# A change to a kernel

A Trainium2 kernel in raw Bass. Each change is traced through the code before it is run; then its result is given, and at the end why.

## The inputs

From the reference program:

~~~python
kernel_name = 'mk_xattn_ffn_d1_seqx_r8_934b3d'
~~~

The reference program's inputs, by name, type and shape:

~~~text
x: float32 [64, 64, 128]
ctx_1024: float32 [64, 64, 128]
L0_xattn_Wq: float32 [128, 128]
L0_xattn_bq: float32 [128]
L0_xattn_Wk: float32 [128, 128]
L0_xattn_bk: float32 [128]
L0_xattn_Wv: float32 [128, 128]
L0_xattn_bv: float32 [128]
L0_xattn_Wo: float32 [128, 128]
L0_xattn_bo: float32 [128]
L0_ffn_shared_w1: float32 [256, 128]
L0_ffn_shared_w2: float32 [128, 256]
L0_ffn_expert_w1: float32 [8, 256, 128]
L0_ffn_expert_w2: float32 [8, 128, 256]
L0_ffn_router_w: float32 [8, 128]
L0_ffn_ln_gamma: float32 [128]
L0_ffn_ln_beta: float32 [128]
~~~

## The kernel

This version passes the check below. Parts that the changes do not touch are left out, as marked.

~~~python
from contextlib import ExitStack
import concourse.bass as bass
from concourse import mybir
ALU = mybir.AluOpType
ACT = mybir.ActivationFunctionType
X = mybir.AxisListType.X
F32 = mybir.dt.float32
F16 = mybir.dt.float16
BF16 = mybir.dt.bfloat16
I32 = mybir.dt.int32
P = 128
D = 128
S = 64
HEADS, HD = 16, 8
QUADS = HEADS // 4
TILE = 128
CH = 256
NB = CH // S
EXPERTS = 8
FE = 256
BLOCKS = EXPERTS + 1
LN_EPS = 1e-5
VW = HD + 1
LNE = 4.1588830833596715
ROW = 2 * D + 4
GATE, TOKEN = 2 * D, 2 * D + 1
def block_program(nc, x, ctx_in, Wq, bq, Wk, bk, Wv, bv, Wo, bo, sw1, sw2, ew1, ew2, rw, gamma, beta, out):
    TOKENS = x.shape[0]
    NCH = TOKENS // CH
    NT = TOKENS // TILE
    SLOTS = -(-((TOKENS + EXPERTS * (TILE - 1)) // TILE) // 8) * 8
    STEPS = SLOTS // 2
    ROWBUFS = 6
    assert (STEPS - 8) % ROWBUFS == 0
    NOWHERE = float(2 * TOKENS)
    SCALE = float(HD) ** -0.5
    W_LOADS = 7
    qk_dram = nc.dram_tensor("qk_terms", (NCH, 2, 4, 4, 32, CH), F16).ap()
    by_expert = nc.dram_tensor("rows_by_expert", (EXPERTS * TOKENS, ROW), F32).ap()
    with ExitStack() as stack:
        def sb(name, shape, dt=F32):
            return stack.enter_context(nc.sbuf_tensor(name, shape, dt))
        def sem(name):
            return stack.enter_context(nc.semaphore(name))
        ident = sb("ident", [P, P])
        identb = sb("identb", [P, P], BF16)
        identh = sb("identh", [P, P], F16)
        w_in = sb("w_in", [P, 4, P])
        wT = sb("wT", [P, 3, P])
        woT = sb("woT", [64, 2, P])
        b_col = sb("b_col", [P, 2])
        bv_col = sb("bv_col", [64, 2])
        bo_row = sb("bo_row", [P, D])
        b_row = sb("b_row", [P, D])
        ln_col = sb("ln_col", [P, 2])
        rw_in = sb("rw_in", [EXPERTS, D])
        rwT = sb("rwT", [D, EXPERTS])
        w1_in = sb("w1_in", [P, BLOCKS, 2, D])
        w2_in = sb("w2_in", [P, BLOCKS, FE])
        sign1 = sb("sign1", [P, BLOCKS, 2, D], F16)
        sign2 = sb("sign2", [P, BLOCKS, FE], F16)
        low1 = sb("low1", [P, 2, D], F16)
        low2 = sb("low2", [P, FE], F16)
        s1 = sb("s1", [P, BLOCKS * 2])
        s1h = sb("s1h", [P, BLOCKS * 2])
        s1n = sb("s1n", [P, BLOCKS * 2])
        s2 = sb("s2", [P, BLOCKS])
        s2h = sb("s2h", [P, BLOCKS])
        s2n = sb("s2n", [P, BLOCKS])
        s2_row = sb("s2_row", [P, BLOCKS, D])
        t1 = sb("t1", [P, BLOCKS, 2, P], F16)
        t2 = sb("t2", [P, BLOCKS, 2, D])
        zeros = sb("zeros", [P, ROW])
        lne = sb("lne", [P, 1])
        x_in = sb("x_in", [P, 2, 2, D])
        c_in = sb("c_in", [P, 2, 2, D])
        x_res = sb("x_res", [P, 2, 2, D])
        stats = sb("stats", [P, 2, 6])
        mv = sb("mv", [P, 2, 2, 2])
        veps = sb("veps", [P, 2, 2])
        rstd = sb("rstd", [P, 2, 2])
        negmean = sb("negmean", [P, 2, 2])
# ... lines 83 to 122 left out
        before = sb("before", [P, P], BF16)
# ... lines 124 to 146 left out
        sl_row = sb("sl_row", [P, SLOTS])
        sl_v1 = sb("sl_v1", [P, SLOTS])
        sl_v2 = sb("sl_v2", [P, SLOTS])
        valid = sb("valid", [P, SLOTS])
        sl_ec = sb("sl_ec", [P, SLOTS])
        sl_base = sb("sl_base", [P, SLOTS])
        tab = sb("tab", [1, 2, SLOTS], I32)
        in_rows = sb("in_rows", [P, ROWBUFS, 2, ROW])
        h32 = sb("h32", [P, 2, CH])
        h_hi = sb("h_hi", [P, 2, CH], F16)
        h_lo = sb("h_lo", [P, 2, CH], F16)
        g32 = sb("g32", [P, 2, 2, 2, CH])
        sh_out = sb("sh_out", [P, 2, 2, D])
        ex_out = sb("ex_out", [P, 2, 2, D])
        o_sum = sb("o_sum", [P, 2, D])
        o_rows = sb("o_rows", [P, 2, 2, D])
        o_idx_f = sb("o_idx_f", [P, 2])
        o_idx = sb("o_idx", [P, 2, 2], I32)
        banks = [stack.enter_context(nc.psum_tensor(f"bank{i}", [P, 512], F32)) for i in range(8)]
        A = banks[0:2]
        ST = banks[2:4]
        AV = banks[4]
        M0, M1, M2 = banks[5:8]
        XT = (banks[0], banks[7])
        F1 = ((banks[1], banks[2]), (banks[3], banks[4]))
        YY = (banks[5], banks[6])
        mats_loaded = sem("mats_loaded")
# ... lines 174 to 184 left out
        out_stored = [sem("out_stored0"), sem("out_stored1")]
# ... lines 186 to 193 left out
        t_turned = sem("t_turned")
        t_kept = sem("t_kept")
# ... lines 196 to 241 left out
        h_chain = sem("h_chain")
        o_chain = sem("o_chain")
        pchain = sem("pchain")
        counts_done = sem("counts_done")
        tab_done = sem("tab_done")
        h_turned = sem("h_turned")
        h32_done = sem("h32_done")
        h_done = sem("h_done")
        f1_done = sem("f1_done")
        g32_done = sem("g32_done")
        f2_done = sem("f2_done")
        parts_done = sem("parts_done")
        sum_done = sem("sum_done")
        o_done = sem("o_done")
        EARLY, LATE = (3, NCH - 5), NCH + 2
        def chunks(eng, body):
            for c in range(EARLY[0]):
                body(c, c % 2, c)
            with eng.Fori(EARLY[0], EARLY[1] - 1, 2) as c:
                body(c, 1, EARLY[0])
                body(c + 1, 0, EARLY[0] + 1)
            for c in range(EARLY[1], LATE):
                body(c, c % 2, c)
        def twos(c, r, shift):
            return (c + (shift + 2 - (r + shift) % 2)) * 8
        def carry_waits(eng):
            eng.sem_inc(carried, 1)
        def v_sums(hp):
            return M1[64 * hp:64 * hp + 64, 0:CH].rearrange("p (bq pp d) -> p bq pp d", pp=2, d=HD)
        def v_part(t, r, hp, lo=0, hi=HD):
            return t[64 * hp:64 * hp + 64, r].rearrange("p b (q hp) pp d -> p hp (b q) pp d", hp=2)[:, hp, :, :, lo:hi]
        def has(j):
            return 0 <= j < NCH
        def steps(eng, body):
            for u in range(4):
                body(u, u % ROWBUFS, u)
            with eng.Fori(4, STEPS - 4 - (ROWBUFS - 1), ROWBUFS) as u:
                for j in range(ROWBUFS):
                    body(u + j, (4 + j) % ROWBUFS, 4 + j)
            for u in range(STEPS - 4, STEPS):
                body(u, u % ROWBUFS, u)
# ... lines 283 to 286 left out
        def _(sp):
            def load_xc(c, r):
                sp.dma_start(x_in[:, r], x_v[c]).then_inc(xc_loaded[r], 16)
                sp.dma_start(c_in[:, r], c_v[c]).then_inc(xc_loaded[r], 16)
            def load_ffn_weights():
                sp.dma_start(w1_in[:, 0], sw1.rearrange("(c f) d -> f c d", f=P)).then_inc(ffn_w_loaded[0], 16)
                sp.dma_start(w2_in[:, 0], sw2).then_inc(ffn_w_loaded[0], 16)
                for half in range(2):
                    e = 4 * half
                    sp.dma_start(w1_in[:, 1 + e:5 + e].rearrange("p e c d -> p (e c) d"),
                                 ew1[e:e + 4].rearrange("e (c f) d -> f (e c) d", f=P)).then_inc(ffn_w_loaded[1 + half], 16)
                    sp.dma_start(w2_in[:, 1 + e:5 + e], ew2[e:e + 4].rearrange("e d f -> d e f")).then_inc(ffn_w_loaded[1 + half], 16)
            load_xc(0, 0)
            for i, w in enumerate((Wq, Wk, Wv)):
# ... lines 301 to 305 left out
            with nc.allow_non_contiguous_dma(reason="512 bytes of biases"):
                for i, b in enumerate((bq, bk)):
                    for m in range(4):
                        sp.dma_start(b_col[32 * m:32 * m + 32, i:i + 1],
                                     b.rearrange("(q m d) -> m d q", m=4, d=HD)[m].unsqueeze(2)).then_inc(b_qk_loaded, 16)
                load_xc(1, 1)
                load_ffn_weights()
# ... lines 313 to 318 left out
            def store_terms(c, r):
                sp.wait_ge(qk_lo_done, (c + 1) * 2)
                for qk in range(2):
                    for t in range(4):
                        part = t % 2 if qk == 0 else t // 2
                        sp.dma_start(qk_dram[c, qk, :, t], qk_hl[:, r, qk, part, :]).then_inc(terms_stored[r], 16)
# ... lines 325 to 333 left out
            def load_res(c, r, used):
                if used:
                    sp.wait_ge(x2_done, c - 1)
                sp.dma_start(x_res[:, r], x_v[c]).then_inc(res_loaded[r], 16)
# ... lines 338 to 350 left out
            def clear_regions():
                for e in range(EXPERTS):
                    sp.dma_start(by_expert[e * TOKENS:e * TOKENS + TILE], zeros[:, :]).then_inc(region_cleared, 16)
            def body(c, r, k):
                if k == 0:
                    clear_regions()
                if has(k):
                    load_res(c, r, k >= 2)
                if has(k + 3):
                    if has(k + 5):
                        sp.wait_ge(xc_turned, c + 4)
                        load_xc(c + 5, 1 - r)
                if has(k + 2):
                    load_terms(c + 2, r, True)
                if has(k + 3):
                    store_terms(c + 3, 1 - r)
# ... lines 367 to 370 left out
            def body(u, m, k):
                if k >= 2:
                    sp.wait_ge(h_turned, u - 1)
                    carry_waits(sp)
                sp.wait_ge(rows_free, u + 1)
                carry_waits(sp)
                for i in range(2):
                    row = sp.value_load(tab[0:1, 0, bass.ds(u * 2 + i, 1)], min_val=0, max_val=EXPERTS * TOKENS - TILE)
                    sp.dma_start(in_rows[:, m, i, :], by_expert[bass.ds(row, TILE), :]).then_inc(rows_loaded[m % 2], 16)
# ... lines 380 to 383 left out
        def _(pool):
            n = [0]
            def then(ins):
                n[0] += 1
                ins.then_inc(pchain, 1)
                pool.wait_ge(pchain, n[0])
# ... lines 390 to 412 left out
            def x_scale(c, r, k):
                pool.wait_ge(stats_done, c + 1)
                if k >= 2:
                    pool.wait_ge(xn_ready, c - 1)
                nc.gpsimd.tensor_tensor(rstd[:, r], veps[:, r], minus_half[:, :], ALU.pow).then_inc(rstd_done, 1)
                pool.wait_ge(rstd_done, c * 2 + 1)
                nc.gpsimd.tensor_tensor(nmr[:, r], negmean[:, r], rstd[:, r], ALU.mult).then_inc(rstd_done, 1)
            for c in range(2):
                x_scale(c, c, c)
            nc.gpsimd.memset(k_t[:, 0], 0.0)
            nc.gpsimd.memset(k_t[:, 1], 0.0).then_inc(k_zeroed, 1)
            for c in range(2, 4):
                x_scale(c, c % 2, c)
            pool.wait_ge(bo_ready, 1)
            def e_low(T, i, k):
                pool.wait_ge(e32_done, T * 2 + 2)
                if k >= 2:
                    pool.wait_ge(av_done, T - 1)
                hi, lo = (t[:, i, 1].rearrange("p a b c -> p (a b c)") for t in (e_hi, e_lo))
                nc.gpsimd.tensor_tensor(lo, e32[:, 1].rearrange("p a b c -> p (a b c)"), hi,
                                        ALU.subtract).then_inc(e_lo_done[1], 1)
            def scale2(c, k):
                pool.wait_ge(stats2_done, c + 1)
                if k >= 1:
                    pool.wait_ge(n2_done, c * 2)
                nc.gpsimd.tensor_tensor(rstd2[:, :], w2var[:, :], minus_half[:, :], ALU.pow).then_inc(rstd2_done, 1)
                pool.wait_ge(rstd2_done, c * 2 + 1)
                nc.gpsimd.tensor_tensor(nmr2[:, :], negmean2[:, :], rstd2[:, :], ALU.mult).then_inc(rstd2_done, 1)
            def scatter(c, r, k):
                pool.wait_ge(dest_done, c + 1)
                if k == 0:
                    pool.wait_ge(region_cleared, EXPERTS * 16)
                pool.wait_ge(row_done, c + 1)
                carry_waits(pool)
                for i in range(2):
                    nc.gpsimd.indirect_dma_start(by_expert, bass.IndirectOffsetOnAxis(ap=dest[:, r, i:i + 1], axis=0),
                                                 rows[:, r, i, :], None).then_inc(scattered[r], 16)
            def body(c, r, k):
                if has(k - 1):
                    pool.wait_ge(res_loaded[1 - r], twos(c, r, -1))
                    nc.gpsimd.tensor_tensor(x_res[:, 1 - r], x_res[:, 1 - r], b_row[:, :].unsqueeze(1).to_broadcast([P, 2, D]),
                                            ALU.add).then_inc(res_ready, 1)
                if has(k):
                    e_low(c * 2, 0, 2 * k)
                if has(k + 4):
                    x_scale(c + 4, r, k + 4)
                if has(k):
                    e_low(c * 2 + 1, 1, 2 * k + 1)
                if has(k - 1):
                    scale2(c - 1, k - 1)
                if has(k - 2):
                    scatter(c - 2, r, k - 2)
            chunks(pool, body)
            def add_and_store(u, m, k):
                r = m % 2
                pool.wait_ge(parts_done, u + 1)
                if k >= 1:
                    pool.wait_ge(o_done, u)
                nc.gpsimd.tensor_tensor(o_sum[:], sh_out[:, r], ex_out[:, r], ALU.add).then_inc(sum_done, 1)
                pool.wait_ge(sum_done, u + 1)
                if k >= 2:
                    pool.wait_ge(out_stored[r], twos(u, r, -2) * 2)
                nc.gpsimd.tensor_tensor(o_rows[:, r], o_sum[:], in_rows[:, m, :, D:2 * D], ALU.add).then_inc(o_done, 1)
                pool.wait_ge(o_done, u + 1)
                pool.sem_inc(rows_free, 1)
                for i in range(2):
                    nc.gpsimd.indirect_dma_start(out, bass.IndirectOffsetOnAxis(ap=o_idx[:, r, i:i + 1], axis=0),
                                                 o_rows[:, r, i, :], None, bounds_check=TOKENS - 1,
                                                 oob_is_err=False).then_inc(out_stored[r], 16)
            pool.sem_inc(rows_free, ROWBUFS)
            steps(pool, add_and_store)
        @block.tensor
        def _(pe):
            mm, tr = nc.tensor.matmul, nc.tensor.transpose
            pe.wait_ge(mats_loaded, 6 * 16)
            pe.wait_ge(consts, 1)
            for i in range(3):
                tr(A[0][:, i * P:(i + 1) * P], w_in[:, i, :], ident[:, :])
            tr(A[0][:, 3 * P:3 * P + EXPERTS], rw_in[:, :], ident[0:EXPERTS, 0:EXPERTS])
            for p in range(2):
                last = tr(A[1][0:64, p * P:(p + 1) * P], w_in[:, 3, 64 * p:64 * p + 64], ident[:, :])
            last.then_inc(w_turned, 1)
            def turn_xc(c, r, k):
                pe.wait_ge(xn_ready, c + 1)
                pe.wait_ge(xc_loaded[r], twos(c, r, 0) * 2)
                if k >= 5:
                    pe.wait_ge(x2_done, c - 4)
# ... lines 500 to 504 left out
            def proj_q(c, r):
                pe.wait_ge(xcT_ready, c + 1)
                mm(M0[:, 0:CH], wT[:, 0, :], xcT[:, r, 0:2, :], start=True, stop=True).then_inc(q_proj, 1)
            def proj_k(c, r, before_it):
                before_it()
                mm(M1[:, 0:CH], wT[:, 1, :], xcT[:, r, 2:4, :], start=True, stop=True).then_inc(k_proj, 1)
            def proj_v(c, r, before_it):
                before_it()
# ... lines 513 to 531 left out
            def turn_negmax(T, i, before_it):
                pe.wait_ge(max_done, T * 2 + 2)
                before_it()
                tr(M2[:, :].bitcast(BF16)[:, 0:P], negmax[:, i, :], identb[:, :]).then_inc(negmax_turned, 1)
            def scores_st(T, r, i, k):
                pe.wait_ge(negmaxT_ready, T + 1)
# ... lines 538 to 580 left out
            def turn_n2(c, r, before_it):
                pe.wait_ge(n2_done, (c + 1) * 2)
                before_it()
                for i in range(2):
                    last = tr(M1[:, i * P:(i + 1) * P], rows[:, r, i, 0:D], ident[:, :])
                last.then_inc(n2_turned, 1)
# ... lines 587 to 622 left out
            def body(c, r, k):
                if has(k):
                    scores_st(c * 2, r, 0, k)
                    scores_a(c * 2 + 1, r, 1, None)
                if has(k - 1):
                    attend(c * 2 - 1, 1 - r, 1, k - 1 + 1)
                if has(k + 1):
                    proj_v(c + 1, 1 - r, lambda: pe.wait_ge(attnT_ready, c - 1) if has(k - 2)
                           else pe.wait_ge(qk_lo_done, (c + 3) * 2))
                if has(k + 3):
                    if k < 2:
                        pe.wait_ge(qk_lo_done, (c + 3) * 2 - 1)
                    turn_xc(c + 3, 1 - r, k + 3)
                if has(k):
                    turn_negmax(c * 2 + 1, 1, lambda: pe.wait_ge(dest_done, c - 2) if has(k - 3)
                                else pe.wait_ge(negmaxT_ready, c * 2 + 1))
                if has(k + 3):
                    proj_q(c + 3, 1 - r)
                if has(k - 2):
                    turn_n2(c - 2, r, lambda: pe.wait_ge(v_lo_done, (c + 2) * 2) if has(k + 1)
                            else pe.wait_ge(attnT_ready, c - 1))
                if has(k):
                    scores_st(c * 2 + 1, r, 1, k + 1)
                if has(k + 3):
                    proj_k(c + 3, 1 - r, lambda: pe.wait_ge(hT_ready, c - 1) if has(k - 2)
                           else pe.wait_ge(v_lo_done, (c + 2) * 2))
                if has(k - 2):
                    route(c - 2, lambda: pe.wait_ge(negmaxT_ready, c * 2 + 2) if has(k)
                          else pe.wait_ge(dest_done, c - 2))
                if has(k):
                    attend(c * 2, r, 0, k)
                if has(k + 1):
                    scores_a(c * 2 + 2, 1 - r, 0, twos(c, r, 1) * 5)
                if has(k - 1):
                    turn_attn(c - 1, 1 - r, lambda: pe.wait_ge(qk_lo_done, (c + 4) * 2) if has(k + 3)
                              else pe.wait_ge(hT_ready, c - 1) if has(k - 2)
                              else pe.wait_ge(v_lo_done, (c + 2) * 2))
                if has(k + 1):
                    turn_negmax(c * 2 + 2, 0, lambda: pe.wait_ge(shifted_done, c - 1) if has(k - 2)
                                else pe.wait_ge(negmaxT_ready, c * 2 + 2))
                if has(k - 1):
                    proj_o(c - 1, lambda: pe.wait_ge(qk_lo_done, (c + 4) * 2 - 1) if has(k + 3)
                           else pe.wait_ge(x2_done, c - 1))
                if has(k - 2):
                    count(c - 2, k, lambda: pe.wait_ge(negmaxT_ready, c * 2 + 3) if has(k + 1)
                          else pe.wait_ge(shifted_done, c - 1))
            chunks(pe, body)
            pe.wait_ge(seen_done, NCH)
            pe.wait_ge(dest_done, NCH)
            mm(M2[:, 0:EXPERTS], ones_b[:, :], seen[:, :], start=True, stop=True).then_inc(counts_done, 1)
            pe.wait_ge(signs, 1)
            pe.wait_ge(max_done, NT * 2)
            pe.wait_ge(e32_done, NT * 2)
            pe.wait_ge(attn_done, NT * 2)
            places = [A[0], A[1], ST[0], ST[1], AV]
            for n in range(4 * BLOCKS):
                e, c = (n % (2 * BLOCKS)) // 2, n % 2
                src = sign1[:, e, c, :] if n < 2 * BLOCKS else sign2[:, e, c * P:(c + 1) * P]
                last = tr(places[n // 8][:, :].bitcast(F16)[:, (n % 8) * P:(n % 8 + 1) * P], src, identh[:, :])
                if n % 8 == 7 or n == 4 * BLOCKS - 1:
                    last.then_inc(t_turned, 1)
            pe.wait_ge(t_kept, 3)
            for e in range(BLOCKS):
                last = mm(places[e // 4][:, (e % 4) * D:(e % 4 + 1) * D], s2[:, e:e + 1].to_broadcast([P, P]), ident[:, :],
                          start=True, stop=True, skip_group_check=True)
            last.then_inc(t_turned, 1)
            pe.wait_ge(t_kept, 6)
            def experts_of(u):
                return [pe.value_load(tab[0:1, 1, bass.ds(u * 2 + i, 1)], min_val=0, max_val=EXPERTS - 1) for i in range(2)]
            def turn_h(u, m, k):
                r = m % 2
                pe.wait_ge(rows_loaded[m % 2], twos(u, m % 2, 0) * 2)
                if k >= 2:
                    pe.wait_ge(h32_done, u - 1)
                for i in range(2):
                    last = tr(XT[r][:, i * TILE:(i + 1) * TILE], in_rows[:, m, i, 0:D], ident[:, :])
                last.then_inc(h_turned, 1)
            def layer1(u, r, k, experts):
                pe.wait_ge(h_done, u + 1)
                if k >= 2:
                    pe.wait_ge(g32_done, u * 2 - 2)
                for c in range(2):
                    for n, h in enumerate((h_hi, h_lo)):
                        last = mm(F1[r][0][:, c * CH:(c + 1) * CH], t1[:, 0, c, :], h[:, r, :], start=(n == 0), stop=(n == 1))
                last.then_inc(f1_done, 1)
                for i, e in enumerate(experts):
                    for c in range(2):
                        for n, h in enumerate((h_hi, h_lo)):
                            last = mm(F1[r][1][:, c * CH + i * TILE:c * CH + (i + 1) * TILE],
                                      t1[:, bass.ds(e + 1, 1), c, :].rearrange("p a b -> p (a b)"),
                                      h[:, r, i * TILE:(i + 1) * TILE], start=(n == 0), stop=(n == 1))
                last.then_inc(f1_done, 1)
            def layer2(u, r, k, experts):
                if k >= 2:
                    pe.wait_ge(parts_done, u - 1)
                for w in range(2):
                    pe.wait_ge(g32_done, u * 2 + 1 + w)
                    for i, e in enumerate(experts):
                        o = YY[r][:, (2 * w + i) * D:(2 * w + i + 1) * D]
                        for c in range(2):
                            wt = t2[:, 0, c, :] if w == 0 else t2[:, bass.ds(e + 1, 1), c, :].rearrange("p a b -> p (a b)")
                            last = mm(o, g32[:, r, w, c, i * TILE:(i + 1) * TILE], wt, start=(c == 0), stop=(c == 1))
                last.then_inc(f2_done, 1)
            def body(u, m, k):
                r = m % 2
                if k + 1 < STEPS:
                    turn_h(u + 1, (m + 1) % ROWBUFS, k + 1)
                if k in (4, STEPS - 4):
                    loaded[1 - r] = experts_of(u - 1)
                loaded[r] = experts_of(u)
                layer1(u, r, k, loaded[r])
                if k >= 1:
                    layer2(u - 1, 1 - r, k - 1, loaded[1 - r])
# ... lines 736 to 741 left out
        def _(act):
# ... lines 743 to 751 left out
            fn(rwT[:, :], A[0][:, 3 * P:3 * P + EXPERTS], ACT.Copy)
            fn(woT[:, :, :], A[1][0:64, 0:2 * P].rearrange("p (a b) -> p a b", a=2), ACT.Copy).then_inc(w_kept, 1)
            def normalise(c, r, k):
                act.wait_ge(rstd_done, (c + 1) * 2)
                if k >= 2:
                    act.wait_ge(xc_turned, c - 1)
                for i in range(2):
                    last = fn(xn[:, r, i, :], x_in[:, r, i, :], ACT.Identity, bias=nmr[:, r, i:i + 1], scale=rstd[:, r, i:i + 1])
                last.then_inc(xn_ready, 1)
            def keep_xcT(c, r, k):
                act.wait_ge(xc_turned, c + 1)
                if k >= 2:
                    act.wait_ge(v_proj, c - 1)
                fn(xcT[:, r], M0[:, 0:512].rearrange("p (a b) -> p a b", a=4), ACT.Copy).then_inc(xcT_ready, 1)
            def q_hi(c, r, k):
                act.wait_ge(q_proj, c + 1)
                if k == 0:
                    act.wait_ge(b_qk_loaded, 8 * 16)
                if k >= 2:
                    act.wait_ge(terms_stored[r], twos(c, r, -2) * 8)
                fn(qk_hl[:, r, 0, 0, :], M0[:, 0:CH], ACT.Identity, bias=b_col[:, 0:1]).then_inc(qk_hi_done, 1)
            def k_hi(c, r):
                act.wait_ge(k_proj, c + 1)
                fn(qk_hl[:, r, 1, 0, :], M1[:, 0:CH], ACT.Identity, bias=b_col[:, 1:2]).then_inc(qk_hi_done, 1)
            def keep_v_hi(c, r, k):
                act.wait_ge(v_proj, c + 1)
                if k >= 2:
                    act.wait_ge(av_done, (c - 1) * 2)
                for hp in range(2):
                    fn(v_part(v_hi, r, hp), v_sums(hp), ACT.Copy).then_inc(v_hi_done, 1)
            def keep_negmaxT(T, i, k):
                act.wait_ge(negmax_turned, T + 1)
                if k >= 1:
                    act.wait_ge(st_done, (T - 1) * 2)
                fn(negmaxT[:, i, :], M2[:, :].bitcast(BF16)[:, 0:P], ACT.Copy).then_inc(negmaxT_ready, 1)
# ... lines 787 to 795 left out
            def keep_attnT(c):
                act.wait_ge(attn_turned, c + 1)
                fn(attnT[:].rearrange("p a b c -> p b a c"), M1[0:64, :].rearrange("p (b a c) -> p b a c", b=NB, a=2), ACT.Copy).then_inc(attnT_ready, 1)
            def keep_hT(c):
                act.wait_ge(n2_turned, c + 1)
                fn(hT32[:, :], M1[:, 0:CH], ACT.Identity, bias=ln_col[:, 1:2], scale=ln_col[:, 0:1]).then_inc(hT_ready, 1)
            def normalise2(c, r):
                act.wait_ge(rstd2_done, (c + 1) * 2)
                for i in range(2):
                    fn(rows[:, r, i, 0:D], rows[:, r, i, D:2 * D], ACT.Identity, bias=nmr2[:, i:i + 1],
                       scale=rstd2[:, i:i + 1]).then_inc(n2_done, 1)
# ... lines 807 to 822 left out
            def body(c, r, k):
                if has(k):
                    exponentials(c * 2, 0, 2 * k, 0)
                    exponentials(c * 2, 0, 2 * k, 1)
                if has(k - 2):
                    normalise2(c - 2, r)
                if has(k + 1):
                    keep_v_hi(c + 1, 1 - r, k + 1)
                if has(k + 3):
                    keep_xcT(c + 3, 1 - r, k + 3)
                if has(k):
                    keep_negmaxT(c * 2 + 1, 1, k)
                if has(k + 3):
                    q_hi(c + 3, 1 - r, k + 3)
                if has(k - 2):
                    keep_hT(c - 2)
                if has(k):
                    exponentials(c * 2 + 1, 1, 2 * k + 1, 0)
                if has(k + 3):
                    k_hi(c + 3, 1 - r)
                if has(k):
                    exponentials(c * 2 + 1, 1, 2 * k + 1, 1)
                if has(k - 1):
                    keep_attnT(c - 1)
                if has(k - 2):
                    act.wait_ge(shifted_done, c - 1)
                    fn(expo[:], shifted[:], ACT.Exp).then_inc(expo_done, 1)
                if has(k + 1):
                    keep_negmaxT(c * 2 + 2, 0, k + 1)
                if has(k + 4):
                    normalise(c + 4, r, k + 4)
            chunks(act, body)
            flat = [t1[:].rearrange("p e c f -> p (e c) f"), t2[:].rearrange("p e c f -> p (e c) f")]
            places = [A[0], A[1], ST[0], ST[1], AV]
            for g in range(5):
                act.wait_ge(t_turned, g + 1)
                src = places[g][:, :].bitcast(F16).rearrange("p (a b) -> p a b", a=8)
                lo, hi = 8 * g, min(8 * g + 8, 4 * BLOCKS)
                edge = min(max(2 * BLOCKS, lo), hi)
                last = None
                for t, (a, b) in enumerate(((lo, edge), (edge, hi))):
                    if b > a:
                        last = fn(flat[t][:, a - t * 2 * BLOCKS:b - t * 2 * BLOCKS, :], src[:, a - lo:b - lo, :], ACT.Copy)
                last.then_inc(t_kept, 1)
            act.wait_ge(t_turned, 6)
            for g in range(3):
                a, b = 4 * g, min(4 * g + 4, BLOCKS)
                last = fn(s2_row[:, a:b, :], places[g][:, 0:(b - a) * D].rearrange("p (a b) -> p a b", b=D), ACT.Copy)
            last.then_inc(t_kept, 1)
            def keep_h(u, r, k):
                act.wait_ge(h_turned, u + 1)
                if k >= 2:
                    act.wait_ge(h_done, u - 1)
                fn(h32[:, r, :], XT[r][:, 0:CH], ACT.Identity, bias=ln_col[:, 1:2], scale=ln_col[:, 0:1]).then_inc(h32_done, 1)
            def silus(u, r, k, experts):
                act.wait_ge(f1_done, u * 2 + 1)
                if k >= 2:
                    act.wait_ge(f2_done, u - 1)
                for c in range(2):
                    last = fn(g32[:, r, 0, c, :], F1[r][0][:, c * CH:(c + 1) * CH], ACT.Silu, scale=s1[:, c:c + 1])
                last.then_inc(g32_done, 1)
# ... lines 884 to 889 left out
            def body(u, m, k):
                r = m % 2
                experts = [act.value_load(tab[0:1, 1, bass.ds(u * 2 + i, 1)], min_val=0, max_val=EXPERTS - 1) for i in range(2)]
                if k + 1 < STEPS:
                    keep_h(u + 1, 1 - r, k + 1)
                silus(u, r, k, experts)
# ... lines 896 to 899 left out
        def _(dve):
            n = [0]
            v = nc.vector
            def then(ins):
                n[0] += 1
                ins.then_inc(chain, 1)
                dve.wait_ge(chain, n[0])
# ... lines 907 to 918 left out
            def x_moments(c, r, k):
                dve.wait_ge(xc_loaded[r], twos(c, r, 0) * 2)
                for i in range(2):
                    v.bn_stats(stats[:, i, :], x_in[:, r, i, :]).then_inc(st_chain, 1)
# ... lines 923 to 929 left out
            def x_eps(c, r):
                dve.wait_ge(st_chain, c * 4 + 4)
                v.tensor_scalar(negmean[:, r], mv[:, r, :, 0], -1.0, None, ALU.mult)
                v.tensor_scalar(veps[:, r], mv[:, r, :, 1], LN_EPS, None, ALU.add).then_inc(stats_done, 1)
            def x_stats(c, r, k):
                x_moments(c, r, k)
                x_aggregate(c, r, k)
                x_eps(c, r)
            def q_lo(c, r):
                dve.wait_ge(qk_hi_done, c * 2 + 1)
                v.scalar_tensor_tensor(qk_hl[:, r, 0, 1, :], M0[:, 0:CH], b_col[:, 0:1], qk_hl[:, r, 0, 0, :],
                                       ALU.add, ALU.subtract).then_inc(qk_lo_done, 1)
            def k_lo(c, r):
                dve.wait_ge(qk_hi_done, c * 2 + 2)
                v.scalar_tensor_tensor(qk_hl[:, r, 1, 1, :], M1[:, 0:CH], b_col[:, 1:2], qk_hl[:, r, 1, 0, :],
                                       ALU.add, ALU.subtract).then_inc(qk_lo_done, 1)
            def v_low(c, r, hp):
                dve.wait_ge(v_hi_done, c * 2 + 1 + hp)
                v.tensor_tensor(v_part(v_lo, r, hp), v_sums(hp), v_part(v_hi, r, hp), ALU.subtract).then_inc(v_lo_done, 1)
            def maxima(T, i, k, hh):
                dve.wait_ge(a_done, T * 2 + 1 + hh)
                if k >= 1:
                    dve.wait_ge(negmax_turned, T - 1)
                v.tensor_reduce(negmax[:, i, 8 * hh:8 * hh + 8], A[hh][:, :].rearrange("p (a b) -> p a b", b=S),
                                X, ALU.max, negate=True).then_inc(max_done, 1)
            def e_low(T, i, k):
                dve.wait_ge(e32_done, T * 2 + 1)
                if k >= 2:
                    dve.wait_ge(av_done, T - 1)
                hi, lo = (t[:, i, 0].rearrange("p a b c -> p (a b c)") for t in (e_hi, e_lo))
                v.tensor_tensor(lo, e32[:, 0].rearrange("p a b c -> p (a b c)"), hi, ALU.subtract).then_inc(e_lo_done[0], 1)
            av = AV[:, :].rearrange("p (b x) -> p b x", b=2)[:, :, 0:16 * VW].rearrange("p b (h pp d) -> p b h pp d", pp=2, d=VW)
            def denominators(T):
                dve.wait_ge(av_done, T + 1)
                for pp in range(2):
                    ps = slice(64 * pp, 64 * pp + 64)
                    v.reciprocal(rden[ps], av[ps, :, :, pp, HD]).then_inc(rden_done, 1)
# ... lines 967 to 979 left out
            def moments2(c, r):
                dve.wait_ge(x2_done, c + 1)
                for i in range(2):
                    v.bn_stats(stats2[:, i, :], rows[:, r, i, D:2 * D]).then_inc(st2_chain, 1)
# ... lines 984 to 990 left out
            def variance2(c):
                dve.wait_ge(st2_chain, c * 4 + 4)
                v.tensor_scalar(negmean2[:, :], mv2[:, :, 0], -1.0, None, ALU.mult)
                v.tensor_scalar(w2var[:, :], mv2[:, :, 1], 1.0 + LN_EPS, LN_EPS * LN_EPS, ALU.mult, ALU.add).then_inc(stats2_done, 1)
            lg = M2[:, 0:2 * EXPERTS].rearrange("p (a b) -> p a b", a=2)
            wide = lambda a: a.unsqueeze(2).to_broadcast([P, 2, EXPERTS])
            def pick_top(c):
                dve.wait_ge(logits_done, c + 1)
                v.tensor_reduce(top[:, :], lg, X, ALU.max).then_inc(pick_chain, 1)
            def pick_shift(c, k):
                dve.wait_ge(pick_chain, c * 4 + 1)
                if k >= 1:
                    dve.wait_ge(expo_done, c)
                v.tensor_tensor(shifted[:], lg, wide(top[:, :]), ALU.subtract).then_inc(shifted_done, 1)
            def pick_rank(c):
                dve.wait_ge(shifted_done, c + 1)
                v.scalar_tensor_tensor(is_top[:], shifted[:], 0.0, rank8[:, :].unsqueeze(1).to_broadcast([P, 2, EXPERTS]),
                                       ALU.is_equal, ALU.mult).then_inc(pick_chain, 1)
            def pick_first(c):
                dve.wait_ge(pick_chain, c * 4 + 2)
                v.tensor_reduce(first[:, :], is_top[:], X, ALU.max).then_inc(pick_chain, 1)
            def pick_onehot(c):
                dve.wait_ge(pick_chain, c * 4 + 3)
                v.tensor_tensor(onehot[:], is_top[:], wide(first[:, :]), ALU.is_equal).then_inc(pick_chain, 1)
            def keep_onehot(c):
                dve.wait_ge(pick_chain, c * 4 + 4)
                v.tensor_copy(onehot_b[:], onehot[:]).then_inc(onehot_done, 1)
            def gate_sum(c):
                dve.wait_ge(expo_done, c + 1)
                if not isinstance(c, int) or c > 0:
                    dve.wait_ge(gate_chain, c * 2)
                v.tensor_reduce(expsum[:, :], expo[:], X, ALU.add).then_inc(gate_chain, 1)
            def gate_and_token(c, r):
                dve.wait_ge(gate_chain, c * 2 + 1)
                v.reciprocal(rows[:, r, :, GATE], expsum[:, :])
                v.tensor_copy(rows[:, r, :, TOKEN], token_no[:, :]).then_inc(row_done, 1)
            def next_tokens(c):
                dve.wait_ge(row_done, c + 1)
                v.tensor_scalar(token_no[:, :], token_no[:, :], float(CH), None, ALU.add).then_inc(gate_chain, 1)
            def place_base(c):
                dve.wait_ge(pos_done, c + 1)
                v.tensor_tensor(pos8[:], M2[:, 0:2 * EXPERTS].rearrange("p (a b) -> p a b", a=2),
                                region8[:, :].unsqueeze(1).to_broadcast([P, 2, EXPERTS]), ALU.add).then_inc(place_chain, 1)
            def place_pick(c):
                dve.wait_ge(place_chain, c * 3 + 1)
                v.tensor_tensor(pos8m[:], pos8[:], onehot[:], ALU.mult).then_inc(place_chain, 1)
                v.tensor_tensor(seen2[:, :], seen[:, :], onehot_b[:, 0, :], ALU.add).then_inc(place_chain, 1)
            def place_rows(c, r):
                dve.wait_ge(place_chain, c * 3 + 2)
                with nc.allow_low_precision(reason="whole numbers below 2 ** 24"):
                    v.tensor_reduce(dest[:, r, :], pos8m[:], X, ALU.add).then_inc(dest_done, 1)
                dve.wait_ge(place_chain, c * 3 + 3)
                v.tensor_tensor(seen[:, :], seen2[:, :], onehot_b[:, 1, :], ALU.add).then_inc(seen_done, 1)
            def quantise(e):
                dve.wait_ge(ffn_w_loaded[(e + 3) // 4], 2 * 16)
                w1, c1, c2 = w1_in[:, e], slice(2 * e, 2 * e + 2), slice(e, e + 1)
                v.tensor_reduce(s1[:, c1], w1, X, ALU.add, apply_absolute_value=True)
                then(v.tensor_reduce(s2[:, c2], w2_in[:, e, :], X, ALU.add, apply_absolute_value=True))
                v.tensor_scalar(s1[:, c1], s1[:, c1], 1.0 / D, 1e-5, ALU.mult, ALU.max)
                then(v.tensor_scalar(s2[:, c2], s2[:, c2], 1.0 / FE, 1e-5, ALU.mult, ALU.max))
                v.tensor_scalar(s1h[:, c1], s1[:, c1], 0.5, None, ALU.mult)
                v.tensor_scalar(s1n[:, c1], s1[:, c1], -0.5, None, ALU.mult)
                v.tensor_scalar(s2h[:, c2], s2[:, c2], 0.5, None, ALU.mult)
                then(v.tensor_scalar(s2n[:, c2], s2[:, c2], -0.5, None, ALU.mult))
                for c in range(2):
                    v.tensor_scalar(low1[:, c, :], w1[:, c, :], s1n[:, 2 * e + c:2 * e + c + 1], None, ALU.is_lt)
                then(v.tensor_scalar(low2[:, :], w2_in[:, e, :], s2n[:, c2], None, ALU.is_lt))
                for c in range(2):
                    v.scalar_tensor_tensor(sign1[:, e, c, :], w1[:, c, :], s1h[:, 2 * e + c:2 * e + c + 1], low1[:, c, :],
                                           ALU.is_gt, ALU.subtract)
                then(v.scalar_tensor_tensor(sign2[:, e, :], w2_in[:, e, :], s2h[:, c2], low2[:, :], ALU.is_gt, ALU.subtract))
            for c in range(2):
                x_stats(c, c, c)
            quantise(0)
            q_lo(0, 0)
            k_lo(0, 0)
            x_stats(2, 0, 2)
            quantise(1)
            q_lo(1, 1)
            k_lo(1, 1)
            x_stats(3, 1, 3)
            quantise(2)
            dve.wait_ge(bv_proj, 1)
            dve.wait_ge(w_loaded, W_LOADS * 16)
            v.tensor_tensor(b_row[:, :], M2[:, 0:D], bo_row[:, :], ALU.add).then_inc(bo_ready, 1)
            for half in range(2):
                v_low(0, 0, half)
# ... lines 1078 to 1082 left out
            quantised = {k: n + 4 for n, k in enumerate((12, 13, 14))}
            quantised_in_wait = {NCH: BLOCKS - 2, NCH + 1: BLOCKS - 1}
            def body(c, r, k):
                if has(k + 4):
# ... lines 1087 to 1174 left out
            then(v.tensor_tensor(sl_v2[:, :], sl_row[:, :], sl_n[:, :], ALU.is_lt))
            then(v.tensor_tensor(valid[:, :], sl_v1[:, :], sl_v2[:, :], ALU.mult))
            then(v.scalar_tensor_tensor(sl_base[:, :], sl_ec[:, :], float(TOKENS), sl_off[:, :], ALU.mult, ALU.add))
            then(v.tensor_copy(tab[0:1, 0, :], sl_base[0:1, :]))
            v.tensor_copy(tab[0:1, 1, :], sl_ec[0:1, :]).then_inc(tab_done, 1)
            def split_h(u, r, k):
                dve.wait_ge(h32_done, u + 1)
                if k >= 2:
                    dve.wait_ge(f1_done, u * 2 - 2)
                v.tensor_copy(h_hi[:, r, :], h32[:, r, :]).then_inc(h_chain, 1)
                dve.wait_ge(h_chain, u + 1)
                v.tensor_tensor(h_lo[:, r, :], h32[:, r, :], h_hi[:, r, :], ALU.subtract).then_inc(h_done, 1)
            def scale_sums(u, m, k, experts):
                r = m % 2
                dve.wait_ge(f2_done, u + 1)
                dve.wait_ge(rows_loaded[m % 2], twos(u, m % 2, 0) * 2)
                if k >= 1:
                    dve.wait_ge(parts_done, u)
                if k >= 2:
                    dve.wait_ge(sum_done, u - 1)
                    dve.wait_ge(out_stored[r], twos(u, r, -2) * 2)
                v.scalar_tensor_tensor(o_idx_f[:, :], in_rows[:, m, :, TOKEN], -NOWHERE, valid[:, bass.ds(u * 2, 2)],
                                       ALU.add, ALU.mult).then_inc(o_chain, 1)
                v.tensor_tensor(sh_out[:, r], YY[r][:, 0:2 * D].rearrange("p (a b) -> p a b", a=2),
                                s2_row[:, 0, :].unsqueeze(1).to_broadcast([P, 2, D]), ALU.mult)
                for i, e in enumerate(experts):
                    v.scalar_tensor_tensor(ex_out[:, r, i, :], YY[r][:, (2 + i) * D:(3 + i) * D], in_rows[:, m, i, GATE:GATE + 1],
                                           s2_row[:, bass.ds(e + 1, 1), :].rearrange("p a b -> p (a b)"), ALU.mult, ALU.mult)
                dve.wait_ge(o_chain, u + 1)
                v.tensor_scalar(o_idx[:, r, :], o_idx_f[:, :], NOWHERE, None, ALU.add).then_inc(parts_done, 1)
            def experts_of(u):
                return [dve.value_load(tab[0:1, 1, bass.ds(u * 2 + i, 1)], min_val=0, max_val=EXPERTS - 1) for i in range(2)]
            def body(u, m, k):
                r = m % 2
                if k + 1 < STEPS:
                    split_h(u + 1, 1 - r, k + 1)
                if k >= 1:
                    scale_sums(u - 1, (m + ROWBUFS - 1) % ROWBUFS, k - 1, experts_of(u - 1))
            dve.wait_ge(t_kept, 6)
            dve.wait_ge(tab_done, 1)
            split_h(0, 0, 0)
            steps(dve, body)
            scale_sums(STEPS - 1, (STEPS - 1) % ROWBUFS, STEPS - 1, experts_of(STEPS - 1))
_INS = ["x", "ctx_1024", "L0_xattn_Wq", "L0_xattn_bq", "L0_xattn_Wk", "L0_xattn_bk", "L0_xattn_Wv", "L0_xattn_bv",
        "L0_xattn_Wo", "L0_xattn_bo", "L0_ffn_shared_w1", "L0_ffn_shared_w2", "L0_ffn_expert_w1", "L0_ffn_expert_w2",
        "L0_ffn_router_w", "L0_ffn_ln_gamma", "L0_ffn_ln_beta"]
def kernel(**inputs):
    import numpy as np
    import concourse.bacc as bacc
    from concourse.bass_utils import run_bass_kernel_spmd
    nc = bacc.Bacc("TRN2", target_bir_lowering=False, num_devices=1)
    arrays, args = {}, []
    for name in _INS:
        a = np.ascontiguousarray(inputs[name])
        if name in ("x", "ctx_1024"):
# ... lines 1230 to 1232 left out
        args.append(nc.dram_tensor("in_" + name, a.shape, mybir.dt.from_np(a.dtype), kind="ExternalInput").ap())
    args.append(nc.dram_tensor("out", arrays["in_x"].shape, F32, kind="ExternalOutput").ap())
# ... lines 1235 to 1238 left out
~~~

## The check

Each version is built for the chip and then run in the instruction-level simulator with its race detector on. The run must end, and the outputs must be finite and agree with the reference within bounds. A version can fail by a data race, a semaphore race, a deadlock, NaN or inf, wrong values, a read of memory that it has not written, or a refusal by the build. The simulator fills memory that was never written with NaN and refuses most reads of bytes that still belong to an earlier tile. The race detector takes semaphore waits and drains, with what follows from them, as order. Queue order serves between TensorE's matmuls and transposes, except in the row-tile case below; on another engine it does not order a compute instruction's write after an earlier compute instruction's read, whatever the distance. It also counts as data races, when nothing orders them, two engines on one PSUM bank and 32-partition quadrant, reads included; two matmuls from different row tiles of one tiling mode into one bank and quadrant; and two Pool instructions in which different Q7 cores both read or both write the same 16 partitions, the cores being counted from each operand's start partition. A wait on an engine's compute instruction covers its earlier compute instructions. Most reads of SBUF or PSUM bytes last written under another tensor's name are refused, padding included.

## Change 1, to the kernel above

~~~diff
--- before.py
+++ after.py
@@ -58,16 +58,16 @@
         w1_in = sb("w1_in", [P, BLOCKS, 2, D])
         w2_in = sb("w2_in", [P, BLOCKS, FE])
         sign1 = sb("sign1", [P, BLOCKS, 2, D], F16)
-        sign2 = sb("sign2", [P, BLOCKS, FE], F16)
+        w2q = sb("w2q", [P, BLOCKS, FE])
         low1 = sb("low1", [P, 2, D], F16)
         low2 = sb("low2", [P, FE], F16)
+        sign2 = sb("sign2", [P, FE], F16)
         s1 = sb("s1", [P, BLOCKS * 2])
         s1h = sb("s1h", [P, BLOCKS * 2])
         s1n = sb("s1n", [P, BLOCKS * 2])
         s2 = sb("s2", [P, BLOCKS])
         s2h = sb("s2h", [P, BLOCKS])
         s2n = sb("s2n", [P, BLOCKS])
-        s2_row = sb("s2_row", [P, BLOCKS, D])
         t1 = sb("t1", [P, BLOCKS, 2, P], F16)
         t2 = sb("t2", [P, BLOCKS, 2, D])
         zeros = sb("zeros", [P, ROW])
@@ -156,9 +156,7 @@
         h_hi = sb("h_hi", [P, 2, CH], F16)
         h_lo = sb("h_lo", [P, 2, CH], F16)
         g32 = sb("g32", [P, 2, 2, 2, CH])
-        sh_out = sb("sh_out", [P, 2, 2, D])
-        ex_out = sb("ex_out", [P, 2, 2, D])
-        o_sum = sb("o_sum", [P, 2, D])
+        o_part = sb("o_part", [P, 2, D])
         o_rows = sb("o_rows", [P, 2, 2, D])
         o_idx_f = sb("o_idx_f", [P, 2])
         o_idx = sb("o_idx", [P, 2, 2], I32)
@@ -251,7 +249,7 @@
         g32_done = sem("g32_done")
         f2_done = sem("f2_done")
         parts_done = sem("parts_done")
-        sum_done = sem("sum_done")
+        part_done = sem("part_done")
         o_done = sem("o_done")
         EARLY, LATE = (3, NCH - 5), NCH + 2
         def chunks(eng, body):
@@ -463,24 +461,17 @@
                 if has(k - 2):
                     scatter(c - 2, r, k - 2)
             chunks(pool, body)
-            def add_and_store(u, m, k):
+            def store_rows(u, m, k):
                 r = m % 2
+                pool.wait_ge(o_done, u + 1)
                 pool.wait_ge(parts_done, u + 1)
-                if k >= 1:
-                    pool.wait_ge(o_done, u)
-                nc.gpsimd.tensor_tensor(o_sum[:], sh_out[:, r], ex_out[:, r], ALU.add).then_inc(sum_done, 1)
-                pool.wait_ge(sum_done, u + 1)
-                if k >= 2:
-                    pool.wait_ge(out_stored[r], twos(u, r, -2) * 2)
-                nc.gpsimd.tensor_tensor(o_rows[:, r], o_sum[:], in_rows[:, m, :, D:2 * D], ALU.add).then_inc(o_done, 1)
-                pool.wait_ge(o_done, u + 1)
                 pool.sem_inc(rows_free, 1)
                 for i in range(2):
                     nc.gpsimd.indirect_dma_start(out, bass.IndirectOffsetOnAxis(ap=o_idx[:, r, i:i + 1], axis=0),
                                                  o_rows[:, r, i, :], None, bounds_check=TOKENS - 1,
                                                  oob_is_err=False).then_inc(out_stored[r], 16)
             pool.sem_inc(rows_free, ROWBUFS)
-            steps(pool, add_and_store)
+            steps(pool, store_rows)
         @block.tensor
         def _(pe):
             mm, tr = nc.tensor.matmul, nc.tensor.transpose
@@ -674,19 +665,21 @@
             pe.wait_ge(max_done, NT * 2)
             pe.wait_ge(e32_done, NT * 2)
             pe.wait_ge(attn_done, NT * 2)
-            places = [A[0], A[1], ST[0], ST[1], AV]
-            for n in range(4 * BLOCKS):
-                e, c = (n % (2 * BLOCKS)) // 2, n % 2
-                src = sign1[:, e, c, :] if n < 2 * BLOCKS else sign2[:, e, c * P:(c + 1) * P]
-                last = tr(places[n // 8][:, :].bitcast(F16)[:, (n % 8) * P:(n % 8 + 1) * P], src, identh[:, :])
-                if n % 8 == 7 or n == 4 * BLOCKS - 1:
-                    last.then_inc(t_turned, 1)
-            pe.wait_ge(t_kept, 3)
-            for e in range(BLOCKS):
-                last = mm(places[e // 4][:, (e % 4) * D:(e % 4 + 1) * D], s2[:, e:e + 1].to_broadcast([P, P]), ident[:, :],
-                          start=True, stop=True, skip_group_check=True)
-            last.then_inc(t_turned, 1)
-            pe.wait_ge(t_kept, 6)
+            for g in range(3):
+                lo, hi = 8 * g, min(8 * g + 8, 2 * BLOCKS)
+                for n in range(lo, hi):
+                    last = tr((A[0], A[1], ST[0])[g][:, :].bitcast(F16)[:, (n - lo) * P:(n - lo + 1) * P],
+                              sign1[:, n // 2, n % 2, :], identh[:, :])
+                last.then_inc(t_turned, 1)
+            for g in range(5):
+                lo, hi = 4 * g, min(4 * g + 4, 2 * BLOCKS)
+                if g >= 3:
+                    pe.wait_ge(t_kept, g - 2)
+                for n in range(lo, hi):
+                    last = tr((ST[1], AV, M0, A[0], A[1])[g][:, (n - lo) * P:(n - lo + 1) * P],
+                              w2q[:, n // 2, (n % 2) * P:(n % 2 + 1) * P], ident[:, :])
+                last.then_inc(t_turned, 1)
+            pe.wait_ge(t_kept, 8)
             def experts_of(u):
                 return [pe.value_load(tab[0:1, 1, bass.ds(u * 2 + i, 1)], min_val=0, max_val=EXPERTS - 1) for i in range(2)]
             def turn_h(u, m, k):
@@ -714,7 +707,7 @@
                 last.then_inc(f1_done, 1)
             def layer2(u, r, k, experts):
                 if k >= 2:
-                    pe.wait_ge(parts_done, u - 1)
+                    pe.wait_ge(o_done, u - 1)
                 for w in range(2):
                     pe.wait_ge(g32_done, u * 2 + 1 + w)
                     for i, e in enumerate(experts):
@@ -852,23 +845,18 @@
                 if has(k + 4):
                     normalise(c + 4, r, k + 4)
             chunks(act, body)
-            flat = [t1[:].rearrange("p e c f -> p (e c) f"), t2[:].rearrange("p e c f -> p (e c) f")]
-            places = [A[0], A[1], ST[0], ST[1], AV]
+            for g in range(3):
+                lo, hi = 8 * g, min(8 * g + 8, 2 * BLOCKS)
+                act.wait_ge(t_turned, g + 1)
+                fn(t1[:].rearrange("p e c f -> p (e c) f")[:, lo:hi, :],
+                   (A[0], A[1], ST[0])[g][:, :].bitcast(F16).rearrange("p (a b) -> p a b", a=8)[:, 0:hi - lo, :],
+                   ACT.Copy).then_inc(t_kept, 1)
             for g in range(5):
-                act.wait_ge(t_turned, g + 1)
-                src = places[g][:, :].bitcast(F16).rearrange("p (a b) -> p a b", a=8)
-                lo, hi = 8 * g, min(8 * g + 8, 4 * BLOCKS)
-                edge = min(max(2 * BLOCKS, lo), hi)
-                last = None
-                for t, (a, b) in enumerate(((lo, edge), (edge, hi))):
-                    if b > a:
-                        last = fn(flat[t][:, a - t * 2 * BLOCKS:b - t * 2 * BLOCKS, :], src[:, a - lo:b - lo, :], ACT.Copy)
-                last.then_inc(t_kept, 1)
-            act.wait_ge(t_turned, 6)
-            for g in range(3):
-                a, b = 4 * g, min(4 * g + 4, BLOCKS)
-                last = fn(s2_row[:, a:b, :], places[g][:, 0:(b - a) * D].rearrange("p (a b) -> p a b", b=D), ACT.Copy)
-            last.then_inc(t_kept, 1)
+                lo, hi = 4 * g, min(4 * g + 4, 2 * BLOCKS)
+                act.wait_ge(t_turned, 4 + g)
+                fn(t2[:].rearrange("p e c f -> p (e c) f")[:, lo:hi, :],
+                   (ST[1], AV, M0, A[0], A[1])[g][:, 0:(hi - lo) * P].rearrange("p (a b) -> p a b", b=P),
+                   ACT.Copy).then_inc(t_kept, 1)
             def keep_h(u, r, k):
                 act.wait_ge(h_turned, u + 1)
                 if k >= 2:
@@ -1058,7 +1046,8 @@
                 for c in range(2):
                     v.scalar_tensor_tensor(sign1[:, e, c, :], w1[:, c, :], s1h[:, 2 * e + c:2 * e + c + 1], low1[:, c, :],
                                            ALU.is_gt, ALU.subtract)
-                then(v.scalar_tensor_tensor(sign2[:, e, :], w2_in[:, e, :], s2h[:, c2], low2[:, :], ALU.is_gt, ALU.subtract))
+                then(v.scalar_tensor_tensor(sign2[:, :], w2_in[:, e, :], s2h[:, c2], low2[:, :], ALU.is_gt, ALU.subtract))
+                v.tensor_scalar(w2q[:, e, :], sign2[:, :], s2[:, c2], None, ALU.mult)
             for c in range(2):
                 x_stats(c, c, c)
             quantise(0)
@@ -1184,37 +1173,35 @@
                 v.tensor_copy(h_hi[:, r, :], h32[:, r, :]).then_inc(h_chain, 1)
                 dve.wait_ge(h_chain, u + 1)
                 v.tensor_tensor(h_lo[:, r, :], h32[:, r, :], h_hi[:, r, :], ALU.subtract).then_inc(h_done, 1)
-            def scale_sums(u, m, k, experts):
+            def finish_rows(u, m, k):
                 r = m % 2
                 dve.wait_ge(f2_done, u + 1)
                 dve.wait_ge(rows_loaded[m % 2], twos(u, m % 2, 0) * 2)
                 if k >= 1:
                     dve.wait_ge(parts_done, u)
-                if k >= 2:
-                    dve.wait_ge(sum_done, u - 1)
-                    dve.wait_ge(out_stored[r], twos(u, r, -2) * 2)
+                for i in range(2):
+                    v.scalar_tensor_tensor(o_part[:, i, :], YY[r][:, (2 + i) * D:(3 + i) * D], in_rows[:, m, i, GATE:GATE + 1],
+                                           in_rows[:, m, i, D:2 * D], ALU.mult, ALU.add).then_inc(part_done, 1)
                 v.scalar_tensor_tensor(o_idx_f[:, :], in_rows[:, m, :, TOKEN], -NOWHERE, valid[:, bass.ds(u * 2, 2)],
                                        ALU.add, ALU.mult).then_inc(o_chain, 1)
-                v.tensor_tensor(sh_out[:, r], YY[r][:, 0:2 * D].rearrange("p (a b) -> p a b", a=2),
-                                s2_row[:, 0, :].unsqueeze(1).to_broadcast([P, 2, D]), ALU.mult)
-                for i, e in enumerate(experts):
-                    v.scalar_tensor_tensor(ex_out[:, r, i, :], YY[r][:, (2 + i) * D:(3 + i) * D], in_rows[:, m, i, GATE:GATE + 1],
-                                           s2_row[:, bass.ds(e + 1, 1), :].rearrange("p a b -> p (a b)"), ALU.mult, ALU.mult)
+                dve.wait_ge(part_done, u * 2 + 2)
+                if k >= 2:
+                    dve.wait_ge(out_stored[r], twos(u, r, -2) * 2)
+                v.tensor_tensor(o_rows[:, r], YY[r][:, 0:2 * D].rearrange("p (a b) -> p a b", a=2), o_part[:],
+                                ALU.add).then_inc(o_done, 1)
                 dve.wait_ge(o_chain, u + 1)
                 v.tensor_scalar(o_idx[:, r, :], o_idx_f[:, :], NOWHERE, None, ALU.add).then_inc(parts_done, 1)
-            def experts_of(u):
-                return [dve.value_load(tab[0:1, 1, bass.ds(u * 2 + i, 1)], min_val=0, max_val=EXPERTS - 1) for i in range(2)]
             def body(u, m, k):
                 r = m % 2
                 if k + 1 < STEPS:
                     split_h(u + 1, 1 - r, k + 1)
                 if k >= 1:
-                    scale_sums(u - 1, (m + ROWBUFS - 1) % ROWBUFS, k - 1, experts_of(u - 1))
-            dve.wait_ge(t_kept, 6)
+                    finish_rows(u - 1, (m + ROWBUFS - 1) % ROWBUFS, k - 1)
+            dve.wait_ge(t_kept, 8)
             dve.wait_ge(tab_done, 1)
             split_h(0, 0, 0)
             steps(dve, body)
-            scale_sums(STEPS - 1, (STEPS - 1) % ROWBUFS, STEPS - 1, experts_of(STEPS - 1))
+            finish_rows(STEPS - 1, (STEPS - 1) % ROWBUFS, STEPS - 1)
 _INS = ["x", "ctx_1024", "L0_xattn_Wq", "L0_xattn_bq", "L0_xattn_Wk", "L0_xattn_bk", "L0_xattn_Wv", "L0_xattn_bv",
         "L0_xattn_Wo", "L0_xattn_bo", "L0_ffn_shared_w1", "L0_ffn_shared_w2", "L0_ffn_expert_w1", "L0_ffn_expert_w2",
         "L0_ffn_router_w", "L0_ffn_ln_gamma", "L0_ffn_ln_beta"]
~~~

### Trace

1. Hunks in order.
 - Declarations: `sign2` shrinks to one [P, FE] F16 buffer, `w2q` [P, BLOCKS, FE] F32 is new, and `s2_row` goes.
 - `sh_out`, `ex_out` and `o_sum` go, and `o_part` [P, 2, D] is new. Semaphore `sum_done` goes and `part_done` is new.
 - Pool: `add_and_store` becomes `store_rows`, with two waits, `rows_free`, and two indirect stores.
 - PE: three F16 groups from `sign1` into A[0], A[1], ST[0], then five F32 groups from `w2q` into ST[1], AV, M0, A[0], A[1], then `t_kept` 8.
 - `layer2` waits on `o_done` in place of `parts_done`.
 - ACT: eight copies to `t1` and `t2`, each with one `t_kept`.
 - `quantise`: writes the single `sign2`, then `w2q[:, e, :]`.
 - DVE: `finish_rows` replaces `scale_sums`; the `t_kept` wait becomes 8; the expert loads go.

2. Space per partition. `sign2` goes from 4608 to 512 bytes, `w2q` adds 9216, and `s2_row` gives back 4608. `sh_out`, `ex_out` and `o_sum` give back 2048 + 2048 + 1024, and `o_part` takes 1024. The net is 3584 bytes less, so space cannot be a new problem.

3. `quantise` hazards. Does `w2q` read `sign2` and `s2` after they land? `then(... sign2 ...)` waits on `chain` before `w2q` is issued. `s2[:, c2]` had its last write under an earlier `then`. Does `quantise(e+1)` overwrite `sign2` while the `w2q` instruction still reads it? Its second instruction, `then(v.tensor_reduce(s2...))`, is waited on, and a wait on a DVE instruction covers the earlier ones, `w2q` included. The new `sign2` write comes three fences later. The same fences protect `low2`. Operands are F16 in SBUF with an F32 [P, 1] scalar and F32 output, all legal.

4. Does PE see the last `w2q` write? The last `w2q` has no increment and no wait of its own. PE waits on `seen_done` NCH, `dest_done` NCH and `signs` 1. The increment of `signs` is in left-out lines, and if it were a bare sequencer increment it would not by itself prove that `w2q` completed. `quantised_in_wait` has NCH + 1 mapped to block 8, the same trip in which chunk NCH - 1 is routed. `place_rows(NCH-1)` increments `dest_done` and `seen_done` from engine instructions. If `quantise(8)` stands ahead of it in that trip, those waits cover `w2q`. The DVE `body` is left out, so its position cannot be read; the name says it fills a wait inside the trip. This remains an open risk, not a finding.

5. Weight turning, counts. PE increments `t_turned` 1, 2, 3 for the F16 groups (n = 0..7, 8..15, 16..17), then 4..8 for the F32 groups (0..3, 4..7, 8..11, 12..15, 16..17). ACT waits 1, 2, 3, then 4..8, and raises `t_kept` to 8. PE's g = 3 waits `t_kept` 1, meaning ACT has left A[0]; g = 4 waits 2, meaning A[1] is free. ACT needs only `t_turned` 1 and 2 for those, so there is no cycle. Four F32 blocks of 128 columns make 512, one bank exactly. The F16 groups hold at most 1024 halves, with even aligned runs, so the Trainium skill's pairing rule for 2-byte transposes (PSUM page) leaves each element at its own address.

6. Is M0 free when g = 2 writes it? It was not used in this phase before. The printed guard of `proj_o` waits for q_lo's increment, which points to its output lying in M0, read by the residual step that yields `x2_done`; those bodies are left out. PE has already waited on `dest_done` NCH. That value depends on `logits_done` for chunk NCH - 1, hence on `hT`, `n2`, the moments and `x2_done` NCH, and each link is a wait. ACT's `keep_xcT` and `q_hi` on M0 are older: the later q projections and `q_lo` were waited for. ST[1] and AV keep their `e32_done` and `attn_done` waits. A and ST[0] are as before. Nothing reaches M0 at that time.

7. After the turning, PE waits `t_kept` 8 before `layer2` writes YY[0] = M0, and DVE waits 8 before reading YY. ACT's M0 copy is therefore finished on both sides.

8. Values. `w2q[d, e, f]` is sign times s2[d]; its transpose gives `t2[f, e, c, d]`, so layer 2 includes the row scale that `s2_row[:, e, :]` used to apply. For F32 block n the index is e = n // 2, half = n % 2, matching `flat` order. Output is shared + gate × expert + residual, the same sum in another order. `s1` is untouched.

9. `finish_rows`, u = 0: two writes of `o_part` raise `part_done` to 2, the wait is 2; the sum writes `o_rows[:, 0]`, `o_done` 1; then `o_idx`, `parts_done` 1. u = 1: before overwriting `o_part` and `o_idx_f`, DVE waits `parts_done` 1, whose instruction follows the sum that read `o_part`, so the write after read closes. u = 2: `twos(2, 0, -2) * 2` is 32, both stores of step 0. u = 3, r = 1: (3 - 1) × 16 = 32. A middle trip u = 10 waits 160, five stored steps of 32. The last, STEPS - 1, has r = 1 and waits (STEPS - 2) × 16. The `out_stored` wait comes ahead of both `o_rows` and `o_idx`.

10. Was anything ordered only by the removed `sum_done`? It guarded `sh_out`, `ex_out` and `o_sum`, which are gone. Pool's own `out_stored` wait guarded `o_rows`; DVE, now the writer, has that wait.

11. Pool reads `o_rows` and `o_idx` by DMA after `o_done` u + 1 and `parts_done` u + 1. `rows_free` follows both waits; `parts_done` covers every DVE read of `in_rows[:, m]`, GATE, residual and TOKEN. PE's read of `in_rows` ended before `h_turned`, on which the chain to `f2_done` rests. SP's load into slot 0 for u = 6 waits `rows_free` 7, that is, step 0 finished.

12. `layer2(2)` waits `o_done` 1. That increment is on the sum of step 0, issued after the wait for both `o_part` writes, which read YY[0], so all DVE reads of YY[0] have ended. The later `o_idx` instruction touches no PSUM. PE and DVE otherwise sit in different banks. PE at `layer2(u)` needs only step u - 2, so the pipeline cannot lock.

13. Operands: each new DVE instruction has one PSUM tensor input, and all operands start at partition 0. The only pair of SBUF inputs, with the pointer scalar, shares a quadrant.

14. Weighing: no printed line shows a fault. The riskiest access is PE's read of `w2q[:, 8]`, closed by `pe.wait_ge(dest_done, NCH)` if the last `quantise` precedes the last `place_rows`; a data race is the alternative. The forecast is a pass.

Verdict before the run: it passes the check (chance of passing: 83 in 100).

### Result

The version passed the check. It also gave the right result on a Trainium2 chip.

## Why change 1 passed

A near version failed with a data race:

~~~text
RaceCondition: Single-core race (core 0)
WRITE(o_idx_f) without proper synchronization with prior op READ(o_idx_f) which is DVE instruction #1042, but this WRITE is only synchronized with DVE instructions through #1041.
Prior Instruction I-8444 : DVE TensorScalarPtr wait:S[o_chain]>=18 out=[dt.int32@o_idx_set+2:[[4, 128], [1, 2]]] in=[dt.float32@o_idx_f_set:[[2, 128], [1, 2]], 8192] op0=AluOpType.add reverse0=False op1=AluOpType.bypass reverse1=False apply_transpose=False is_tensor_scalar_addr=False is_scalar_tensor_tensor=False is_tensor_tensor_scan=False negate_second_output=False  update:S[parts_done]++1
[cut]
~~~

From that version to this one:

~~~diff
--- before.py
+++ after.py
@@ -1179,5 +1179,5 @@
                 dve.wait_ge(rows_loaded[m % 2], twos(u, m % 2, 0) * 2)
                 if k >= 1:
-                    dve.wait_ge(o_done, u)
+                    dve.wait_ge(parts_done, u)
                 for i in range(2):
                     v.scalar_tensor_tensor(o_part[:, i, :], YY[r][:, (2 + i) * D:(3 + i) * D], in_rows[:, m, i, GATE:GATE + 1],
~~~

The easiest place to break was the reuse of the single-buffered `o_idx_f` in `finish_rows`. Its reader, `v.tensor_scalar(o_idx[:, r, :], o_idx_f[:, :], NOWHERE, ...)`, is the last instruction of a step and increments `parts_done`. `o_done` is incremented one instruction earlier, by the `o_rows` sum. The next step's `dve.wait_ge(parts_done, u)` therefore covers the reader and, with it, the earlier read of `o_part`.

The near version waited on `o_done`, u instead. Its message shows the gap: the wait `o_chain>=18` marks the reader of step 17, DVE instruction #1042, and the write of `o_idx_f` in step 18 was synchronized only through #1041, the sum. The check states the deciding rule: queue order on an engine other than TensorE does not order a compute instruction's write after an earlier compute instruction's read, and a wait on an engine's compute instruction covers its earlier compute instructions, not later ones.

The old kernel had the same single buffer and the same `parts_done` wait. Each `o_rows` half is guarded by DVE's `out_stored` wait, which in the old kernel guarded `o_idx` there while Pool had its own for `o_rows`. `layer2` may wait on `o_done`, since that sum is the last reader of YY.

The trace in hindsight. Step 9 decided it: it rests reuse of `o_part` and `o_idx_f` on `parts_done`, though it names only the sum as the covered reader and leaves unsaid that the `o_idx` instruction reads `o_idx_f`.

Step 13 is false: "each new DVE instruction has one PSUM tensor input" omits `w2q`, whose input `sign2` is in SBUF. "The only pair of SBUF inputs" is also off: there is `sign2` with `s2` as well as the `in_rows` slice with the GATE scalar, all starting at partition 0. Step 12's "needs only step u - 2" omits `g32_done` of step u.

Step 4 rested on left-out lines, as did part of step 6; the pass shows no race there. Step 14 named `w2q` the riskiest access, not `o_idx_f`.

To carry over. When work moves between engines and a step gains several completion semaphores, check that what guards each single buffer covers its last reader: a wait on the semaphore of that reader or of a later compute instruction of that engine, an explicit drain, or what follows from such waits and drains, not a wait on an instruction just before it alone.
